# A change to a kernel

A Trainium2 kernel in raw Bass. Each change is traced through the code before it is run; then its result is given, and at the end why.

## The inputs

From the reference program:

~~~python
kernel_name = 'mk_xattn_seq_d1_seqx_r2_80a393'
~~~

The reference program's inputs, by name, type and shape:

~~~text
x: float32 [16, 512, 512]
ctx_1024: float32 [16, 512, 512]
L0_xattn_Wq: float32 [512, 512]
L0_xattn_bq: float32 [512]
L0_xattn_Wk: float32 [512, 512]
L0_xattn_bk: float32 [512]
L0_xattn_Wv: float32 [512, 512]
L0_xattn_bv: float32 [512]
L0_xattn_Wo: float32 [512, 512]
L0_xattn_bo: float32 [512]
L0_xattn_ln1_g: float32 [512]
L0_xattn_ln1_b: float32 [512]
L0_xattn_W1: float32 [512, 2048]
L0_xattn_b1: float32 [2048]
L0_xattn_W2: float32 [2048, 512]
L0_xattn_b2: float32 [512]
L0_xattn_ln2_g: float32 [512]
L0_xattn_ln2_b: float32 [512]
~~~

## The kernel

This version passes the check below. Parts that the changes do not touch are left out, as marked.

~~~python
import numpy as np
import concourse.bass as bass
from concourse import mybir
from contextlib import ExitStack
F32 = mybir.dt.float32
F32R = mybir.dt.float32r
BF16 = mybir.dt.bfloat16
U32 = mybir.dt.uint32
F16 = mybir.dt.float16
ALU = mybir.AluOpType
ACT = mybir.ActivationFunctionType
AX_X = mybir.AxisListType.X
P = 128
HEADS = 16
MASKED = -1e30
LN_EPS = 1e-5
# ... lines 17 to 22 stand in the diff
        self.n, self.parity = n, n % 2
def due(window, slot, slots, items, first, span=1):
    for back in range(BACK + 1):
        k = slot + slots * back - first
        if 0 <= k < span and 0 <= window - back < items:
            yield Item(window - back), k
def after_first(steps):
    return [(item, k) for item, k in steps if item.n]
def wait_for(eng, sem, per, item, c):
    if per * item.n + c > 0:
        eng.wait_ge(sem, per * item.n + c)
def side_by_side(first, second, start, pace):
    at = 0
    for _ in first:
        at += 1
        if at > start and (at - start) % pace == 0:
            next(second)
    for _ in second:
        pass
class Bounds:
    def __init__(self, nc, stack, w1, w2, b1, g1, be1):
        def sb(name, shape, dt=F32):
# ... lines 45 to 51 stand in the diff
            at = b1_cols + n * norm_cols
# ... lines 53 to 73 stand in the diff
    GROUPS = HEADS // 4
    HD = D // HEADS
    QT = S // P
    VW = 3 * HD + 2
    SLOTS = 12 * GROUPS
    SCALE = float(HD) ** -0.5
    PROB_BIAS = PROB_BITS * float(np.log(2.0))
    assert D == S == 512 and HD == 32 and B % 2 == 0 and B > BACK
# ... lines 82 to 92 left out
             ("k", 2), ("q", 2), ("k", 3), ("q", 3)]
    KQ_INDEX = {u: n for n, u in enumerate(u for u in UNITS if u[0] != "v")}
    GROUP_READY = {t: OUT + 4 * UNITS.index(("q", t)) + 1 for t in range(GROUPS)}
# ... lines 96 to 103 stand in the diff
    ST_UNITS = [((0, 0),), ((1, 0), (3, 3 * P)), ((2, 0),)]
    ST_WIDTH = [4 * P, 4 * P, 2 * P]
    FIRST = ("v", "c", "k", "q")
    FIRST_SPLITS = {at: [(w, j) for j in range(KT)] for w, at in (("k", LIN + 1), ("q", LIN + 5))}
    FIRST_TURN = [("v", j // 2) if j % 2 == 0 else ("c", j // 2) for j in range(2 * KT)]
    SHARED_MOVES = 2
    NCHUNK = 2 * KT
    CONSTS = 5 + 6 + 3 + 2
    RAW = KT
    PROBS = 4
    def sem(name):
        return stack.enter_context(nc.semaphore(name))
    with ExitStack() as held:
        def sb(name, shape, dt):
            return held.enter_context(nc.sbuf_tensor(name, shape, dt))
        with ExitStack() as place:
            place.enter_context(nc.sbuf_tensor("first_at", [P, 4, KT, S], F32))
# ... lines 121 to 126 left out
        W = {w: sb(f"w{w}", [P, 2, KT, D], F32R) for w in "vkq"}
        raw = sb("raw", [P, RAW, D], F32)
# ... lines 129 to 136 left out
        bias = {"k": sb("bk", [P, GROUPS], F32), "q": sb("bq", [P, GROUPS], F32)}
# ... lines 138 to 142 left out
        lin_ps = held.enter_context(nc.psum_tensor("lin_ps", [P, 2, 512], F32))
        max_ps = held.enter_context(nc.psum_tensor("max_ps", [P, 2, 512], F32))
        st_ps = held.enter_context(nc.psum_tensor("st_ps", [P, 2, 512], F32))
# ... lines 146 to 150 left out
    raw_loaded = [sem(f"raw_loaded{i}") for i in range(RAW)]
    hi_done = sem("hi_done")
    lo_done = sem("lo_done")
# ... lines 154 to 166 left out
    st_done = sem("st_done")
    exp_done = sem("exp_done")
    pl_done = sem("pl_done")
    pv_done = sem("pv_done")
    o_step = sem("o_step")
    o_out = sem("o_out")
    def chunk_of(kind, j):
        return {"c": 3 * KT, "x": 4 * KT}[kind] + j
# ... lines 175 to 178 left out
        for kind, j in chunks:
# ... lines 180 to 183 left out
        for part in range(3):
# ... lines 185 to 188 left out
    def sync(sp):
        sources = {"v": weights["v"], "c": cT[0], "k": weights["k"], "q": weights["q"]}
        for kind, j in FIRST_TURN + [(k, j) for k in "kq" for j in range(KT)]:
# ... lines 192 to 194 left out
            if (kind, j) == ("k", KT - 1):
                for w in "kq":
                    sp.dma_start(bias[w][:, :], biases[w]).then_inc(const_loaded, 16)
        for j in range(KT):
            sp.dma_start(raw[:, j, :], xT[0, j * P:(j + 1) * P, :]).then_inc(raw_loaded[j], 16)
# ... lines 200 to 202 left out
        for src, at in bounds.small_at:
            sp.dma_start(bounds.small[:, at], src).then_inc(bounds.small_loaded, 16)
        def source(a, item, j):
            return a[item.n, j * P:(j + 1) * P, :]
# ... lines 207 to 216 stand in the diff
                    sp.wait_ge(bounds.spread, 16)
                    sp.dma_start(raw[:, 0, :], bounds.rows.rearrange("p c -> (p c)").rearrange("(a n) -> a n", a=1)
                                 .to_broadcast([P, 4 * P])).then_inc(bounds.gathered, 16)
                for t in range(GROUPS):
                    for item, _ in due(window, s, SLOTS, B, GROUP_READY[t]):
                        wait_for(sp, lin_out, len(UNITS), item, UNITS.index(("q", t)) + 1)
                        wait_for(sp, st_done, SLOTS, item, 12 * t + 12 - SLOTS)
                        for n, (dst, src) in enumerate(heads_moves(t)):
                            if item.n == 0 and t < SHARED_MOVES and n % 2:
                                continue
                            sp.dma_start(dst, src).then_inc(heads_loaded[t], 16)
                if (window, s) == (B, FIRST_LOADS):
                    sp.wait_ge(lin_step, SLOTS * (B - 1) + 4 * UNITS.index(("v", QT - 1)) + 4)
                    for i in range(2):
                        sp.wait_ge(stored[i], 32 * GROUPS // 2)
# ... lines 232 to 235 left out
                for j in range(KT):
                    for item, _ in after_first(due(window, s, SLOTS, B, CTX_LOAD + j)):
                        src = source(cT, item, j)
# ... lines 239 to 244 stand in the diff
                        wait_for(sp, lo_done, NCHUNK, item, chunk_of("c", j) + 1)
                        sp.dma_start(raw[:, j, :], src).then_inc(raw_loaded[j], 16)
                for t in range(GROUPS):
                    for item, _ in due(window, s, SLOTS, B, PV_AT + 12 * t + 14):
                        f = t * P
                        dst = ctx_rows[item.n * S:(item.n + 1) * S, f:f + P]
                        dst = dst.rearrange("(q p) n -> p q n", p=P)
                        src = onorm[:, t % 2, :, :, :].rearrange("p q h d -> p q (h d)")
                        wait_for(sp, o_out, HEADS, item, 4 * t + 4)
                        sp.dma_start(dst[1:P, 0, :], src[1:P, 0, :]).then_inc(stored[t % 2], 16)
                        sp.dma_start(dst[:, 1:QT, :], src[:, 1:QT, :]).then_inc(stored[t % 2], 16)
# ... lines 256 to 264 left out
    def gpsimd(pool):
# ... lines 266 to 288 left out
        for window in range(B + BACK):
            for s in range(SLOTS):
                for item, k in due(window, s, SLOTS, B, ST_AT, SLOTS):
                    w = ST_WIDTH[k % 3]
                    wait_for(pool, exp_done, SLOTS, item, k + 1)
# ... lines 294 to 299 stand in the diff
            wait_for(act, raw_loaded[j], 48 if j < SCANS else 32, item, 16 if kind == "x" else 0)
            act.activation(acts[kind][:, 0, j, :], raw[:, j, :], ACT.Copy).then_inc(hi_done, 1)
        def split_first(n, loaded, src, parts):
            act.wait_ge(loaded, 16)
            act.activation(parts[:, 0, :], src, ACT.Copy).then_inc(hi_done, 1)
        first_split(FIRST_TURN, split_first)
        for window in range(B + BACK):
            for s in range(SLOTS):
# ... lines 308 to 343 left out
                for item, k in due(window, s, SLOTS, B, ST_AT, SLOTS):
# ... lines 345 to 348 left out
                    act.activation(probs[:, k % PROBS, 0:w], st_ps[:, k % 2, 0:w], ACT.Exp, bias=PROB_BIAS,
                                   scale=SCALE)
                    act.activation(prob_hi[:, k % 4, 0:w], st_ps[:, k % 2, 0:w], ACT.Exp, bias=PROB_BIAS,
                                   scale=SCALE
                                   ).then_inc(exp_done, 1)
                yield
    def vector(dve):
# ... lines 356 to 364 left out
        def scales(dve):
            w1, w2, b1, norm = (bounds.top[:, n:n + 1] for n in range(4))
            value, power, scale, evac = bounds.value, bounds.power, bounds.scale, bounds.evac
            dve.wait_ge(bounds.kept, B + 1)
            dve.tensor_scalar(value[:, 0:2], bounds.top[:, 0:2], 1e-12, None, ALU.max).then_inc(bounds.step, 1)
            dve.tensor_scalar(value[:, 2:3], norm, NORM_BOUND, 1e-12, ALU.mult, ALU.max).then_inc(bounds.step, 1)
            dve.tensor_scalar(evac[:, 0:1], norm, 2.0 * D, None, ALU.mult).then_inc(bounds.step, 1)
            dve.wait_ge(bounds.step, 3)
            dve.scalar_tensor_tensor(out=value[:, 3:4], in0=w1, scalar=evac[:, 0:1], in1=b1,
                                     op0=ALU.mult, op1=ALU.add).then_inc(bounds.step, 1)
            dve.wait_ge(bounds.step, 4)
            dve.tensor_scalar(value[:, 3:4], value[:, 3:4], 1e-12, None, ALU.max).then_inc(bounds.step, 1)
            dve.wait_ge(bounds.step, 5)
            dve.tensor_scalar(power[:, :].bitcast(U32), value[:, :].bitcast(U32), 0x7F800000, None, ALU.bitwise_and
                              ).then_inc(bounds.step, 1)
# ... lines 380 to 393 stand in the diff
                    first_split(FIRST_SPLITS.get(s, []), split_first)
                if (window, s) == (0, SLOTS - 1):
                    dve.wait_ge(bounds.small_loaded, 16 * len(bounds.small_at))
                    for column, at in ((2, bounds.b1_part), (3, bounds.norm_part)):
                        dve.tensor_reduce(bounds.top[:, column:column + 1], bounds.small[:, at], AX_X, ALU.max,
                                          apply_absolute_value=True).then_inc(bounds.seen, 1)
                for item, _ in due(window, s, SLOTS, B, SCAN_LOOK):
# ... lines 401 to 412 stand in the diff
                    dve.tensor_reduce(bounds.top[:, :], raw[:, 0, :].rearrange("p (r c) -> p c r", c=4), AX_X, ALU.max
                                      ).then_inc(bounds.kept, 1)
                    scales(dve)
                for h in range(HEADS):
                    t, i = h // 4, h % 4
                    o = o_ps[:, h % 2, 0:QT * VW].rearrange("p (q w) -> p q w", w=VW)
                    for item, _ in due(window, s, SLOTS, B, PV_AT + 3 * h + 3):
                        wait_for(dve, pv_done, SLOTS, item, 3 * h + 3)
# ... lines 421 to 499 left out
    def tensor(pe):
# ... lines 501 to 560 left out
        def values(window, s):
            for item, k in due(window, s, SLOTS, B, PV_AT, SLOTS):
# ... lines 563 to 568 left out
                for m, (kt, at) in enumerate(ST_UNITS[c]):
                    for q in range(kt, QT):
# ... lines 571 to 575 left out
                        last = pe.matmul(o[:, HD:3 * HD + 1], prob_lo[:, k % 4, col:col + P],
                                         v[:, HD:3 * HD + 1], start=False, stop=(c == 2),
                                         skip_group_check=True)
                last.then_inc(pv_done, 1)
        def masks(window, s, opens):
            for item, k in due(window, s, SLOTS, B, ST_AT, SLOTS):
                unit = ST_UNITS[k % 3]
                tiles = st_ps[:, k % 2, :].rearrange("p (c n) -> p c n", n=P)[:, 0:KT:unit[-1][1] // P or KT, :]
                if opens:
                    wait_for(pe, exp_done, SLOTS, item, k + 1 - 2)
                last = pe.matmul(tiles, identb[:, :], mask_k[:, 0:len(unit), :] if k % 3 else mask_k0[:, :, :],
# ... lines 587 to 589 left out
        for window in range(B + BACK):
# ... lines 591 to 604 left out
    programs = Programs(sync, gpsimd, scalar, vector, tensor)
    programs.full_slots = SLOTS * B
    programs.row_stores = 32 * GROUPS // 2
# ... lines 608 to 615 stand in the diff
    programs.o_read = (o_out, HEADS * B)
    return programs
class Programs:
# ... lines 619 to 622 left out
class Early:
    def __init__(self, nc, stack, d):
        self.RAW, self.U = 4, 2
        with ExitStack() as place:
            def sb(name, shape, dt=F32):
                return place.enter_context(nc.sbuf_tensor(name, shape, dt))
# ... lines 629 to 635 left out
        self.raw_loaded = [stack.enter_context(nc.semaphore(f"w_loaded{i}")) for i in range(self.RAW)]
        self.o_loaded = [stack.enter_context(nc.semaphore(f"o_loaded{u}")) for u in range(self.U)]
        self.x_loaded = stack.enter_context(nc.semaphore("x_loaded"))
# ... lines 639 to 641 left out
    def load_blocks(self, sp, u, rows, loaded):
        for b in range(P // 32):
            src = rows.rearrange("(a t) (j b f) -> b t j a f", t=32, f=32, b=P // 32)[b]
            dst = self.o_in[32 * b:32 * b + 32, u, :].rearrange("t (j a f) -> t j a f", f=32, a=P // 32)
# ... lines 646 to 650 left out
    def load_first(self, sp, ctx_rows, x, wo, columns):
        T = self.U * P
# ... lines 653 to 655 left out
        for tile, src in columns:
            sp.dma_start(tile[:, :], src).then_inc(self.columns_loaded, 16)
    def load_vectors(self, sp, vectors):
        for names, loaded in ((FRONT_VECTORS, self.front_loaded), (BACK_VECTORS, self.back_loaded)):
            for v in names:
                src = vectors[v].rearrange("(a n) -> a n", a=1)
                sp.dma_start(self.vec[v][:, :], src.to_broadcast([P, src.shape[1]])).then_inc(loaded, 16)
def feed(nc, stack, ctx_rows, x, wo, w1, w2, b1c, bvc, early, out, bounds, before):
    N, D = x.shape
    FF = w1.shape[1]
    KT, FT = D // P, FF // P
    U = early.U
    T = U * P
    CHUNKS = N // T
    SLOTS = FT
    assert early.RAW == KT
    assert D == 512 and FT == 16 and N % T == 0 and CHUNKS % 2 == 0 and CHUNKS > BACK
    LOAD = 0
    ADD_BO = 2
    OTR = 2
    PROJ = 5
    RES = 7
# ... lines 678 to 690 stand in the diff
    raw_loaded, o_loaded, x_loaded = early.raw_loaded, early.o_loaded, early.x_loaded
    front_loaded, back_loaded = early.front_loaded, early.back_loaded
    x1_rows = nc.dram_tensor("x1_rows", [T, D], F32, kind="Internal").ap()
    with ExitStack() as held:
        def sb(name, shape, dt=F32):
            return held.enter_context(nc.sbuf_tensor(name, shape, dt))
# ... lines 697 to 703 stand in the diff
        W1 = sb("W1", [P, 2, KT, FF], F16)
        x1_halves = sb("x1_halves", [P, 2, 2, KT, T], F16)
# ... lines 706 to 717 stand in the diff
        gate = sb("gate", [P, 2, 1])
        sd = sb("sd", [P, 2, U])
        ve = sb("ve", [P, 2, U])
# ... lines 721 to 727 stand in the diff
    bv_hi = sem("bv_hi")
    bv_lo = sem("bv_lo")
    bv_done = sem("bv_done")
# ... lines 731 to 743 left out
    ln_sd = [sem("ln1_sd"), sem("ln2_sd")]
    ln_scaled = [sem("ln1_scaled"), sem("ln2_scaled")]
    ln_out = [sem("ln1_out"), sem("ln2_out")]
# ... lines 747 to 777 stand in the diff
        def token_rows(a, item):
            return a[item.n * T:(item.n + 1) * T, :]
        for window in range(CHUNKS + BACK):
            for s in range(SLOTS):
                for item, _ in after_first(due(window, s, SLOTS, CHUNKS, LOAD)):
# ... lines 783 to 785 left out
                    for i in range(2):
                        sp.wait_ge(early.stored[i], before.row_stores * (item.n // 2 + 1))
# ... lines 788 to 801 left out
                for item, _ in due(window, s, SLOTS, CHUNKS, STORE):
                    dst = token_rows(out, item).rearrange("(u p) n -> p u n", p=P)
# ... lines 804 to 807 left out
    def gpsimd(pool):
        for window in range(CHUNKS + BACK):
            for s in range(SLOTS):
                for u in range(U):
                    if (window, s) == (0, BV_AT + 2 + u):
                        pool.wait_ge(x_loaded, 16)
                        pool.wait_ge(bo_step, 3)
                        pool.tensor_tensor(x_in[:, u, :], x_in[:, u, :], (vec["bo"] if u else bo_row0)[:, :], ALU.add
                                           ).then_inc(bo_added, 1)
                    for item, _ in after_first(due(window, s, SLOTS, CHUNKS, ADD_BO + u)):
                        wait_for(pool, x_loaded, 16, item, 16)
                        added = vec["bo"] if u or item.parity else bo_row0
                        pool.tensor_tensor(x_in[:, u, :], x_in[:, u, :], added[:, :], ALU.add
                                           ).then_inc(bo_added, 1)
                    for item, _ in due(window, s, SLOTS, CHUNKS, X1_TURN + u):
                        wait_for(pool, x1_stored[u], 16, item, 16)
                        if item.n == 0:
# ... lines 825 to 830 stand in the diff
            wait_for(act, ln_var[norm], 1, item, 1)
            act.activation(sd[:, norm, :], ve[:, norm, :], ACT.Sqrt).then_inc(ln_sd[norm], 1)
        for window in range(CHUNKS + BACK):
            for s in range(SLOTS):
                for kind, at in ((0, OTR), (1, X1_TURN)):
                    for u in range(U):
                        for item, _ in due(window, s, SLOTS, CHUNKS, at + (1 + 2 * u, u)[kind]):
                            n = U * kind + u
                            both = turned[:, item.parity, :, :, u * P:(u + 1) * P]
# ... lines 840 to 846 left out
                            else:
                                wait_for(act, ctx_turned, U, item, u + 1)
                                if item.n == 0 and u == 0:
                                    act.wait_ge(*before.outputs_staged)
# ... lines 851 to 853 left out
                            act.activation(both[:, 0, :, :], block_turned[:, :, :], ACT.Copy).then_inc(turned_hi, 1)
                if (window, s) == (0, OTR + 1):
                    act.wait_ge(early.columns_loaded, 32)
                    act.activation(bv_parts[:, 0, :, :], bvc[:, :].unsqueeze(2).to_broadcast([P, KT, P]), ACT.Copy
                                   ).then_inc(bv_hi, 1)
                for n in weights_due(window, s):
                    act.wait_ge(raw_loaded[n % RAW], 16 * (n // RAW + 1))
# ... lines 861 to 873 stand in the diff
                for item, _ in due(window, s, SLOTS, CHUNKS, RES2 + 1):
                    root(1, item)
# ... lines 876 to 889 stand in the diff
            dve.bn_stats(stats[:, norm, u, :], tile).then_inc(ln_step[norm], 1)
        def variance(norm, item, tiles):
            wait_for(dve, ln_step[norm], LNS, item, U)
# ... lines 893 to 896 left out
            dve.tensor_scalar(ve[:, norm, :], mv[:, norm, :, 1], LN_EPS, None, ALU.add).then_inc(ln_var[norm], 1)
            for u, tile in enumerate(tiles):
# ... lines 899 to 901 left out
        def normalise(norm, item, tiles):
# ... lines 903 to 914 left out
            for u, tile in enumerate(tiles):
                wait_for(dve, ln_scaled[norm], U, item, u + 1)
                dve.scalar_tensor_tensor(out=tile, in0=tile, scalar=z[:, u:u + 1],
                                         in1=vec[f"be{norm + 1}"][:, :], op0=ALU.mult, op1=ALU.add
                                         ).then_inc(ln_out[norm], 1)
        for window in range(CHUNKS + BACK):
            for s in range(SLOTS):
                if (window, s) == (0, OTR):
                    dve.wait_ge(*before.v_read)
# ... lines 924 to 930 stand in the diff
                    dve.wait_ge(bo_step, 1)
                    dve.tensor_copy(bo_row0[0:1, :], vec["bo"][0:1, :]).then_inc(bo_step, 1)
                    dve.wait_ge(bo_step, 2)
                    dve.tensor_tensor(vec["bo"][:, :], front[:, 1, :], vec["bo"][:, :], ALU.add
                                      ).then_inc(bo_step, 1)
                for kind, at in ((0, OTR), (1, X1_TURN)):
                    for u in range(U):
                        for item, _ in due(window, s, SLOTS, CHUNKS, at + (2 * u, u)[kind]):
# ... lines 939 to 943 left out
                for kind, at in ((0, OTR), (1, X1_TURN)):
                    for u in range(U):
                        for item, _ in due(window, s, SLOTS, CHUNKS, at + (1 + 2 * u, u)[kind]):
                            n = U * kind + u
                            wait_for(dve, turned_hi, 2 * U, item, n + 1)
                            if kind:
                                both = x1_halves[:, item.parity, :, :, u * P:(u + 1) * P]
                                dve.scalar_tensor_tensor(out=both[:, 1, :, :], in0=block_turned[:, :, :],
                                                         scalar=scale_x1, in1=both[:, 0, :, :], op0=ALU.mult,
                                                         op1=ALU.subtract).then_inc(turned_lo, 1)
                                continue
                            both = turned[:, item.parity, :, :, u * P:(u + 1) * P]
                            dve.tensor_tensor(both[:, 1, :, :], block_turned[:, :, :], both[:, 0, :, :], ALU.subtract
                                              ).then_inc(turned_lo, 1)
                if (window, s) == (0, OTR + 1):
                    dve.wait_ge(bv_hi, 1)
                    dve.tensor_tensor(bv_parts[:, 1, :, :], bvc[:, :].unsqueeze(2).to_broadcast([P, KT, P]),
# ... lines 961 to 979 stand in the diff
                        statistics(0, item, u, tile)
                        if u == U - 1:
# ... lines 982 to 1006 stand in the diff
            for s in range(SLOTS):
                if (window, s) == (0, BV_AT):
                    pe.wait_ge(bv_lo, 1)
                    pe.wait_ge(*before.lin_read)
                    pe.wait_ge(w_lo, KT)
                    for j in range(KT):
                        for m, (aa, aw) in enumerate(((0, 0), (0, 1), (1, 0))):
                            last = pe.matmul(front[:, 1, :], bv_parts[:, aa, j, :], Wo[:, aw, j, :],
                                             start=(j == 0 and m == 0), stop=(j == KT - 1 and m == 2))
                    last.then_inc(bv_done, 1)
                for u in range(U):
                    for item, half in due(window, s, SLOTS, CHUNKS, PROJ + 2 * u, 2):
# ... lines 1019 to 1025 left out
                        for j in range(half * KT // 2, (half + 1) * KT // 2):
                            for m, (aa, aw) in enumerate(((0, 0), (0, 1), (1, 0))):
                                last = pe.matmul(front[:, u, :], turned[:, item.parity, aa, j, u * P:(u + 1) * P],
# ... lines 1029 to 1032 left out
                for item, f in due(window, s, SLOTS, CHUNKS, FFN1, FT):
                    if f == 0:
                        wait_for(pe, turned_lo, 2 * U, item, 2 * U)
                    if item.n == 0:
                        pe.wait_ge(w_lo, w1_chunks(f))
                        if f == 0:
                            pe.wait_ge(*before.max_read)
                    wait_for(pe, h_out, FT, item, f + 1 - 2)
                    for j in range(KT):
                        for m, (aw, aa) in enumerate(((0, 0), (0, 1), (1, 0))):
                            last = pe.matmul(h_ps[:, f % 2, 0:T], W1[:, aw, j, f * P:(f + 1) * P],
# ... lines 1044 to 1062 stand in the diff
INPUTS = ["xT", "cT", "x", "Wq", "Wk", "Wv", "Wo", "W1", "W2", "bq", "bk", "bv", "b1",
          "bo", "g1", "be1", "b2", "g2", "be2"]
FEED_AFTER = 38
FEED_PACE = 2
def build(nc, a, out):
    tokens, d = a["x"].shape
    ctx_rows = nc.dram_tensor("ctx_rows", [tokens, d], F32, kind="Internal").ap()
    vectors = {v: a[v] for v in FRONT_VECTORS + BACK_VECTORS}
    with ExitStack() as stack:
        bounds = Bounds(nc, stack, a["W1"], a["W2"], a["b1"], a["g1"], a["be1"])
# ... lines 1073 to 1120 left out
~~~

## The check

Each version is built for the chip and then run in the instruction-level simulator with its race detector on. The run must end, and the outputs must be finite and agree with the reference within bounds. A version can fail by a data race, a semaphore race, a deadlock, NaN or inf, wrong values, a read of memory that it has not written, or a refusal by the build. The simulator fills memory that was never written with NaN and refuses most reads of bytes that still belong to an earlier tile.

## Change 1, to the kernel above

~~~diff
--- before.py
+++ after.py
@@ -17,6 +17,7 @@
 PROB_BITS = 10
 NORM_BOUND = 24.0
 HALF_TOP = 16384.0
+SUM_TOP = 8192.0
 BACK = 2
 class Item:
     def __init__(self, n):
@@ -45,7 +46,9 @@
             return stack.enter_context(nc.sbuf_tensor(name, shape, dt))
         def sem(name):
             return stack.enter_context(nc.semaphore(name))
-        self.large = [w1.rearrange("r (c n) -> (r c) n", n=512), w2.rearrange("r (c n) -> (r c) n", n=512)]
+        self.w1, self.w2 = (w.rearrange("r (c n) -> (r c) n", n=512) for w in (w1, w2))
+        self.pairs = w2.shape[0] // (2 * P)
+        self.mixed_w2 = nc.dram_tensor("mixed_w2", [P, self.pairs, 7, 256], F32, kind="Internal").ap()
         b1_cols, norm_cols = b1.shape[1], g1.shape[0] // P
         self.small_at = [(b1, slice(0, b1_cols))]
         for n, v in enumerate((g1, be1)):
@@ -53,21 +56,29 @@
             self.small_at.append((v.rearrange("(p n) -> p n", p=P), slice(at, at + norm_cols)))
         self.b1_part, self.norm_part = slice(0, b1_cols), slice(b1_cols, b1_cols + 2 * norm_cols)
         self.small = sb("scan_small", [P, b1_cols + 2 * norm_cols])
-        self.part = sb("scan_part", [P, 2])
+        self.part = sb("scan_part", [P, 1])
         self.top = sb("scan_top", [P, 4])
         self.value = sb("scale_value", [P, 4])
         self.power = sb("scale_power", [P, 4])
         self.scale = sb("scale", [P, 4])
         self.evac = sb("scale_evac", [P, 4])
+        self.less = sb("scale_less", [P, 1])
         self.rows = nc.dram_tensor("scan_rows", [P, 4], F32, kind="Internal").ap()
         self.cleared = sem("scan_cleared")
         self.small_loaded = sem("scan_small_loaded")
         self.seen = sem("scan_seen")
+        self.mixed = sem("w2_mixed")
+        self.mix_stored = sem("w2_mix_stored")
         self.kept = sem("scan_kept")
         self.spread = sem("scan_spread")
         self.gathered = sem("scan_gathered")
         self.step = sem("scale_step")
         self.ready = sem("scales_ready")
+    def tiles(self, step):
+        w, k = (self.w2, step) if step < self.pairs else (self.w1, step - self.pairs)
+        return [w[(2 * k + n) * P:(2 * k + n + 1) * P, :] for n in (1, 0)]
+    def column(self, step):
+        return 1 if step < self.pairs else 0
 def attention(nc, stack, xT, cT, weights, biases, ctx_rows, stored, load_first, load_vectors, bounds):
     B, D, S = xT.shape
     KT = D // P
@@ -96,8 +107,11 @@
     FIRST_LOADS = LIN + 4 * UNITS.index(("v", QT - 1)) + 5 - SLOTS
     VECTOR_LOADS = GROUP_READY[GROUPS - 1] - SLOTS + 1
     SCAN_LOAD = 44
-    SCAN_LOOK = SLOTS + 6
-    SCANS = len(bounds.large)
+    SCAN_LOOK = SLOTS + 3
+    SUMS = SLOTS + 1
+    DIFFS = SLOTS + 4
+    MIX_STORE = SLOTS + 7
+    SCANS = 2
     MAX_UNITS = [(0, (0, 1, 2, 3)), (1, (0, 1)), (1, (2, 3)), (2, (0,)), (2, (1,)), (2, (2,)), (2, (3,)),
                  (3, (0,)), (3, (1,)), (3, (2,)), (3, (3,))]
     NMAX = len(MAX_UNITS)
@@ -207,10 +221,16 @@
         for window in range(B + BACK):
             for s in range(SLOTS):
                 for item, _ in due(window, s, SLOTS, B, SCAN_LOAD):
-                    for n in range(SCANS):
-                        src = bounds.large[n][item.n * P:(item.n + 1) * P, :]
+                    for n, src in enumerate(bounds.tiles(item.n)):
                         wait_for(sp, lo_done, NCHUNK, item, chunk_of("x", n) + 1)
                         sp.dma_start(raw[:, n, :], src).then_inc(raw_loaded[n], 16)
+                for item, _ in due(window, s, SLOTS, B, MIX_STORE):
+                    if item.n < bounds.pairs:
+                        blocks = raw[:, :, :].rearrange("p i (h n) -> p (i h) n", n=256)
+                        wait_for(sp, bounds.mixed, 4, item, 4)
+                        for at, src in ((slice(0, 2), blocks[:, 0:4:3, :]), (slice(2, 4), blocks[:, 1:3, :]),
+                                        (slice(4, 7), blocks[:, 4:7, :])):
+                            sp.dma_start(bounds.mixed_w2[:, item.n, at, :], src).then_inc(bounds.mix_stored, 16)
                 if (window, s) == (B, SCAN_LOOK - SLOTS + 2):
                     sp.wait_ge(bounds.kept, B)
                     sp.dma_start(bounds.rows, bounds.top[:, :]).then_inc(bounds.spread, 16)
@@ -239,6 +259,8 @@
                         wait_for(sp, lo_done, NCHUNK, item, chunk_of("x", j) + 1 - NCHUNK)
                         if j < SCANS:
                             wait_for(sp, bounds.seen, SCANS, item, 2)
+                        if item.n <= bounds.pairs:
+                            wait_for(sp, bounds.mix_stored, 48, item, 0)
                         sp.dma_start(raw[:, j, :], src).then_inc(raw_loaded[j], 16)
                     for item, _ in after_first(due(window, s, SLOTS, B, X_LOAD + 2 * j)):
                         src = source(xT, item, j)
@@ -294,6 +316,25 @@
                     wait_for(pool, pv_done, SLOTS, item, k + 1 - 4)
                     pool.tensor_tensor(prob_lo[:, k % 4, 0:w], probs[:, k % PROBS, 0:w],
                                        prob_hi[:, k % 4, 0:w], ALU.subtract).then_inc(pl_done, 1)
+                for item, n in due(window, s, SLOTS, B, SUMS, 2):
+                    if item.n < bounds.pairs:
+                        b = raw[:, :, :].rearrange("p i (h n) -> p (i h) n", n=256)
+                        for i in range(SCANS):
+                            wait_for(pool, raw_loaded[i], 48, item, 32)
+                        wait_for(pool, lo_done, NCHUNK, item, chunk_of("x", KT - 1) + 1)
+                        if n == 0:
+                            pool.tensor_tensor(b[:, 4:6, :], b[:, 0:3:2, :], b[:, 1:4:2, :], ALU.add
+                                               ).then_inc(bounds.mixed, 1)
+                        else:
+                            pool.tensor_tensor(b[:, 6, :], b[:, 1, :], b[:, 2, :], ALU.add).then_inc(bounds.mixed, 1)
+                for item, n in due(window, s, SLOTS, B, DIFFS, 2):
+                    if item.n < bounds.pairs:
+                        b = raw[:, :, :].rearrange("p i (h n) -> p (i h) n", n=256)
+                        wait_for(pool, bounds.seen, SCANS, item, SCANS + 2)
+                        wait_for(pool, bounds.mixed, 4, item, 2)
+                        out, less = ((0, 2), (3, 1))[n]
+                        pool.tensor_tensor(b[:, out, :], b[:, out, :], b[:, less, :], ALU.subtract
+                                           ).then_inc(bounds.mixed, 1)
                 yield
     def scalar(act):
         def split(item, kind, j):
@@ -380,14 +421,16 @@
             dve.wait_ge(bounds.step, 6)
             dve.reciprocal(scale[:, :], power[:, :]).then_inc(bounds.step, 1)
             dve.wait_ge(bounds.step, 7)
-            dve.tensor_scalar(scale[:, :], scale[:, :], HALF_TOP, None, ALU.mult).then_inc(bounds.step, 1)
-            dve.wait_ge(bounds.step, 8)
+            dve.tensor_scalar(scale[:, 0:4:2], scale[:, 0:4:2], HALF_TOP, None, ALU.mult).then_inc(bounds.step, 1)
+            dve.tensor_scalar(scale[:, 1:4:2], scale[:, 1:4:2], SUM_TOP, None, ALU.mult).then_inc(bounds.step, 1)
+            dve.wait_ge(bounds.step, 9)
             dve.tensor_tensor(evac[:, 0:1], scale[:, 0:1], scale[:, 2:3], ALU.mult).then_inc(bounds.step, 1)
             dve.tensor_tensor(evac[:, 1:2], scale[:, 1:2], scale[:, 3:4], ALU.mult).then_inc(bounds.step, 1)
-            dve.wait_ge(bounds.step, 10)
+            dve.wait_ge(bounds.step, 11)
             dve.reciprocal(evac[:, 2:4], evac[:, 0:2]).then_inc(bounds.step, 1)
-            dve.wait_ge(bounds.step, 11)
+            dve.wait_ge(bounds.step, 12)
             dve.tensor_tensor(evac[:, 0:1], evac[:, 2:3], scale[:, 3:4], ALU.mult).then_inc(bounds.ready, 1)
+            dve.tensor_scalar(bounds.less[:, :], evac[:, 3:4], -1.0, None, ALU.mult).then_inc(bounds.ready, 1)
         for window in range(B + BACK):
             for s in range(SLOTS):
                 if window == 0:
@@ -401,12 +444,12 @@
                     for n in range(SCANS):
                         wait_for(dve, raw_loaded[n], 48, item, 32)
                     wait_for(dve, bounds.kept, 1, item, 0)
-                    dve.tensor_reduce(bounds.part[:, :], raw[:, 0:SCANS, :], AX_X, ALU.max,
+                    dve.tensor_reduce(bounds.part[:, :], raw[:, 0:SCANS, :].rearrange("p i n -> p (i n)"), AX_X, ALU.max,
                                       apply_absolute_value=True).then_inc(bounds.seen, SCANS)
                     wait_for(dve, bounds.seen, SCANS, item, SCANS + 2)
                     if item.n == 0:
                         dve.wait_ge(bounds.cleared, 1)
-                    top = bounds.top[:, 0:SCANS]
+                    top = bounds.top[:, bounds.column(item.n):bounds.column(item.n) + 1]
                     dve.tensor_tensor(top, top, bounds.part[:, :], ALU.max).then_inc(bounds.kept, 1)
                 if (window, s) == (B, SCAN_LOOK - SLOTS + 10):
                     dve.wait_ge(bounds.gathered, 16)
@@ -608,8 +651,8 @@
     programs.inputs_read = (lin_step, SLOTS * B)
     programs.outputs_staged = (heads_loaded[GROUPS - 1], 192 * B)
     programs.v_read = (pv_done, SLOTS * (B - 1))
-    programs.first_heads_read = (st_done, SLOTS * (B - 1) + SLOTS // 2)
-    programs.heads_read = (st_done, SLOTS * (B - 1) + 3 * SLOTS // 4)
+    programs.heads_read = [(st_done, SLOTS * (B - 1) + 12 * (t + 1)) for t in range(GROUPS)]
+    programs.probs_read = (pv_done, SLOTS * B)
     programs.lin_read = (lin_out, len(UNITS) * B)
     programs.max_read = (max_read, NMAX * GROUPS * B)
     programs.st_read = (exp_done, SLOTS * B)
@@ -678,13 +721,16 @@
     NORM1 = 10
     X1_TURN = 14
     FFN1 = 16
-    FFN2 = FFN1 + 4
+    FFN2 = FFN1 + 6
     RES2 = FFN2 + FT
     STORE = RES2 + 4
     W1Q = FF // 512
     RAW = early.RAW
-    HS = 8
-    HF = 4
+    PAIRS = FT // 2
+    PRODUCTS = 7
+    HALVES = ((0, 1, 2, 3), (4, 5, 6))
+    HS = 4
+    HF = 2
     def sem(name):
         return stack.enter_context(nc.semaphore(name))
     raw, o_in, x_in, vec = early.raw, early.o_in, early.x_in, early.vec
@@ -697,7 +743,8 @@
         def skip(name, nbytes):
             sb(name, [P, nbytes], mybir.dt.uint8)
         Wo = sb("Wo", [P, 2, KT, D], F32R)
-        skip("at_vectors", 16384)
+        skip("at_vectors", 12288)
+        y = sb("y", [P, U, D])
         turned = sb("turned", [P, 2, 2, KT, T], F32R)
         skip("over_probs", 16384)
         skip("at_early", 16384)
@@ -706,12 +753,11 @@
         x1 = sb("x1", [P, 2, U, D])
         block_turned = sb("block_turned", [P, KT, P])
         bo_row0 = sb("bo_row0", [P, D])
-        skip("over_V", 25088 - 12288 + 2048)
-        W2 = sb("W2", [P, 2, FT, D], F16)
-        hs = sb("hs", [P, HS, 2, T], F16)
-        hf = sb("hf", [P, HF, T])
-        y = sb("y", [P, U, D])
-        skip("over_rest", 16384 + 9216)
+        hs = sb("hs", [P, HS, 2, PRODUCTS, P], F16)
+        skip("over_V", 25088 - 12288 + 2048 - 14336)
+        hf = sb("hf", [P, HF, PRODUCTS + 2, P])
+        W2 = sb("W2", [P, PAIRS, 2, PRODUCTS, 256], F16)
+        skip("over_rest", 65536 + 9216 - 9216 - 57344)
         b1s = sb("b1s", [P, FT])
         stats = sb("stats", [P, 2, U, 6])
         mv = sb("mv", [P, 2, U, 2])
@@ -721,7 +767,7 @@
         rs = sb("rs", [P, 2, 3, U])
         front = held.enter_context(nc.psum_tensor("front", [P, 2, 512], F32))
         h_ps = held.enter_context(nc.psum_tensor("h_ps", [P, 2, 512], F32))
-        acc = held.enter_context(nc.psum_tensor("acc", [P, 2, U, 512], F32))
+        acc = held.enter_context(nc.psum_tensor("acc", [P, 4, 512], F32))
     w_hi = sem("w_hi")
     w_lo = sem("w_lo")
     b1_scaled = sem("b1_scaled")
@@ -747,31 +793,53 @@
     b2_added = sem("b2_added")
     h_done = sem("h_done")
     h_out = sem("h_out")
+    h_mixed = sem("h_mixed")
+    h_hi = sem("h_hi")
     h_lo = sem("h_lo")
     ffn_done = sem("ffn_done")
-    y_done = sem("y_done")
+    y_part = sem("y_part")
     y_stored = sem("y_stored")
-    chunks = [(wo.rearrange("(k p) n -> k p n", p=P)[j], Wo[:, :, j, :]) for j in range(KT)]
-    for q in range(W1Q):
-        chunks += [(w1[j * P:(j + 1) * P, q * 512:(q + 1) * 512], W1[:, :, j, q * 512:(q + 1) * 512])
-                   for j in range(KT)]
-        chunks += [(w2.rearrange("(k p) n -> k p n", p=P)[f], W2[:, :, f, :])
-                   for f in range(q * FT // W1Q, (q + 1) * FT // W1Q)]
+    wo_chunks = [(wo.rearrange("(k p) n -> k p n", p=P)[j], Wo[:, :, j, :]) for j in range(KT)]
+    w1_at = [(w1[j * P:(j + 1) * P, q * 512:(q + 1) * 512], W1[:, :, j, q * 512:(q + 1) * 512])
+             for q in range(W1Q) for j in range(KT)]
+    mixed = bounds.mixed_w2.rearrange("p a m n -> p (a m n)")
+    blocks = W2[:, :, :, :, :].rearrange("p a h m n -> p (a h m) n")
+    w2_at = []
+    for c in range(PAIRS * PRODUCTS // 2):
+        at, end = (2 * PRODUCTS * (g // PRODUCTS) + g % PRODUCTS for g in (2 * c, 2 * c + 1))
+        parts = [blocks[:, n + at:n + end + 1:end - at, :] for n in (0, PRODUCTS)]
+        w2_at.append((mixed[:, c * 512:(c + 1) * 512], parts))
+    order = [("w1", n) for n in range(8)] + [("w2", n) for n in range(4)] + [("w1", n) for n in range(8, 12)]
+    order += [("w2", n) for n in range(4, 11)] + [("w1", n) for n in range(12, 16)]
+    order += [("w2", n) for n in range(11, len(w2_at))]
+    chunks = wo_chunks + [{"w1": w1_at, "w2": w2_at}[w][n] for w, n in order]
     def w1_chunks(f):
-        q = f // (FT // W1Q)
-        return KT + q * (KT + FT // W1Q) + KT
-    def w2_chunks(f):
-        return w1_chunks(f) + f % (FT // W1Q) + 1
+        return KT + order.index(("w1", 4 * (f // (FT // W1Q)) + KT - 1)) + 1
+    def w2_chunks(p):
+        return KT + order.index(("w2", (PRODUCTS * (p + 1) - 1) // 2)) + 1
+    def heads_group(n):
+        last = 2 * n + 1
+        end = 9216 + 7168 * (last // PRODUCTS) + 512 * (PRODUCTS + last % PRODUCTS + 1)
+        return min((end - 1) // 16384, 3)
     def split_slot(n):
-        return n if n < KT else PROJ + (n - KT) * 3 // 4
+        return n if n < KT else PROJ + (n - KT) * 2 // 3
+    def part_of(n, part):
+        if n >= KT and order[n - KT][0] == "w2":
+            return chunks[n][1][part]
+        return chunks[n][1][:, part, :]
+    def raw_of(n):
+        if n >= KT and order[n - KT][0] == "w2":
+            return raw[:, n % RAW, :].rearrange("p (h n) -> p h n", h=2)
+        return raw[:, n % RAW, :]
     def weights_due(window, slot):
         if window < BACK:
             return [n for n in range(len(chunks)) if split_slot(n) == slot + SLOTS * window]
         return []
     LNS = 2 * U + 5
     scale_w1, scale_w2, scale_x1, scale_h = (bounds.scale[:, n:n + 1] for n in range(4))
-    h_evac, y_evac = bounds.evac[:, 0:1], bounds.evac[:, 3:4]
-    weight_scale = [None] * KT + ([scale_w1] * KT + [scale_w2] * (FT // W1Q)) * W1Q
+    h_evac, y_evac, y_less = bounds.evac[:, 0:1], bounds.evac[:, 3:4], bounds.less[:, 0:1]
+    weight_scale = [None] * KT + [{"w1": scale_w1, "w2": scale_w2}[w] for w, _ in order]
+    acc_products = acc[:, :, :].rearrange("p b (h n) -> p (b h) n", h=2)
     BV_AT = PROJ - 1
     bv_parts = turned[:, 1, :, :, 0:P]
     def sync(sp):
@@ -825,6 +893,15 @@
                             pool.wait_ge(back_loaded, 16 * len(BACK_VECTORS))
                         t = x1[:, item.parity, u, :]
                         pool.tensor_tensor(t, t, vec["b2"][:, :], ALU.add).then_inc(b2_added, 1)
+                for item, k in due(window, s, SLOTS, CHUNKS, FFN1 + 2, FT):
+                    if k % 2 == 0:
+                        p = k // 2
+                        h = hf[:, p % HF, :, :]
+                        wait_for(pool, h_out, FT, item, 2 * p + 2)
+                        pool.tensor_tensor(h[:, 3:5, :], h[:, 2:9:6, :], h[:, 0:2, :], ALU.add).then_inc(h_mixed, 1)
+                        pool.tensor_tensor(h[:, 5:7, :], h[:, 0:9:8, :], h[:, 1:3, :], ALU.subtract
+                                           ).then_inc(h_mixed, 1)
+                        pool.tensor_tensor(h[:, 7, :], h[:, 1, :], h[:, 2, :], ALU.add).then_inc(h_mixed, 1)
                 yield
     def scalar(act):
         def root(norm, item):
@@ -861,13 +938,15 @@
                     if n == 0:
                         act.wait_ge(*before.inputs_read)
                     if n == KT:
-                        act.wait_ge(bounds.ready, 1)
-                    if n == 2 * KT:
-                        act.wait_ge(*before.first_heads_read)
+                        act.wait_ge(bounds.ready, 2)
+                    if n >= KT and order[n - KT][0] == "w2":
+                        act.wait_ge(*before.heads_read[heads_group(order[n - KT][1])])
+                    if n == len(chunks) - 1:
+                        act.wait_ge(*before.o_read)
                     if n < KT:
-                        act.activation(chunks[n][1][:, 0, :], raw[:, n % RAW, :], ACT.Copy).then_inc(w_hi, 1)
+                        act.activation(part_of(n, 0), raw[:, n % RAW, :], ACT.Copy).then_inc(w_hi, 1)
                     else:
-                        act.activation(chunks[n][1][:, 0, :], raw[:, n % RAW, :], ACT.Copy, scale=weight_scale[n]
+                        act.activation(part_of(n, 0), raw_of(n), ACT.Copy, scale=weight_scale[n]
                                        ).then_inc(w_hi, 1)
                 for item, _ in due(window, s, SLOTS, CHUNKS, NORM1):
                     root(0, item)
@@ -876,14 +955,22 @@
                 for item, f in due(window, s, SLOTS, CHUNKS, FFN1, FT):
                     if item.n == 0 and f == 0:
                         act.wait_ge(b1_scaled, 1)
-                        act.wait_ge(*before.heads_read)
+                        act.wait_ge(*before.heads_read[0])
+                    p = f // 2
                     wait_for(act, h_done, FT, item, f + 1)
-                    wait_for(act, h_lo, FT, item, f + 1 - HF)
-                    wait_for(act, ffn_done, FT, item, f + 1 - HS)
-                    act.activation(hf[:, f % HF, :], h_ps[:, f % 2, 0:T], ACT.Relu,
-                                   bias=b1s[:, f:f + 1], scale=h_evac)
-                    act.activation(hs[:, f % HS, 0, :], h_ps[:, f % 2, 0:T], ACT.Relu,
+                    wait_for(act, h_lo, PAIRS, item, p + 1 - HF)
+                    to = hf[:, p % HF, 0:2, :] if f % 2 else hf[:, p % HF, 2:9:6, :]
+                    act.activation(to, h_ps[:, f % 2, 0:T].rearrange("p (u n) -> p u n", u=U), ACT.Relu,
                                    bias=b1s[:, f:f + 1], scale=h_evac).then_inc(h_out, 1)
+                for item, k in due(window, s, SLOTS, CHUNKS, FFN1 + 3, FT):
+                    if k % 2 == 0:
+                        p = k // 2
+                        if item.n == 0 and p == 0:
+                            act.wait_ge(*before.probs_read)
+                        wait_for(act, h_mixed, 3 * PAIRS, item, 3 * p + 3)
+                        wait_for(act, ffn_done, FT, item, 2 * (p + 1 - HS))
+                        act.activation(hs[:, p % HS, 0, :, :], hf[:, p % HF, 1:1 + PRODUCTS, :], ACT.Copy
+                                       ).then_inc(h_hi, 1)
                 yield
     def vector(dve):
         def statistics(norm, item, u, tile):
@@ -924,7 +1011,7 @@
                 if (window, s) == (0, BV_AT + 1):
                     dve.wait_ge(front_loaded, 16 * len(FRONT_VECTORS))
                     dve.wait_ge(early.columns_loaded, 32)
-                    dve.wait_ge(bounds.ready, 1)
+                    dve.wait_ge(bounds.ready, 2)
                     dve.tensor_scalar(b1s[:, :], b1c[:, :], scale_h, None, ALU.mult).then_inc(b1_scaled, 1)
                     dve.wait_ge(bv_done, 1)
                     dve.tensor_tensor(bo_row0[:, :], front[:, 1, :], vec["bo"][:, :], ALU.add).then_inc(bo_step, 1)
@@ -961,19 +1048,18 @@
                                       bv_parts[:, 0, :, :], ALU.subtract).then_inc(bv_lo, 1)
                 for n in weights_due(window, s):
                     dve.wait_ge(w_hi, n + 1)
-                    dst = chunks[n][1]
                     if n < KT:
-                        dve.tensor_tensor(dst[:, 1, :], raw[:, n % RAW, :], dst[:, 0, :], ALU.subtract
+                        dve.tensor_tensor(part_of(n, 1), raw[:, n % RAW, :], part_of(n, 0), ALU.subtract
                                           ).then_inc(w_lo, 1)
                     else:
-                        dve.scalar_tensor_tensor(out=dst[:, 1, :], in0=raw[:, n % RAW, :], scalar=weight_scale[n],
-                                                 in1=dst[:, 0, :], op0=ALU.mult, op1=ALU.subtract
+                        dve.scalar_tensor_tensor(out=part_of(n, 1), in0=raw_of(n), scalar=weight_scale[n],
+                                                 in1=part_of(n, 0), op0=ALU.mult, op1=ALU.subtract
                                                  ).then_inc(w_lo, 1)
                 for u in range(U):
                     for item, _ in due(window, s, SLOTS, CHUNKS, RES + 2 * u):
                         wait_for(dve, proj_done, U, item, u + 1)
                         wait_for(dve, bo_added, U, item, u + 1)
-                        wait_for(dve, y_done, U, item, -U)
+                        wait_for(dve, y_part, 6, item, -6)
                         tile = x1[:, item.parity, u, :]
                         dve.tensor_tensor(tile, front[:, u, :], x_in[:, u, :], ALU.add).then_inc(res_done, 1)
                         wait_for(dve, res_done, U, item, u + 1)
@@ -982,25 +1068,43 @@
                             variance(0, item, [x1[:, item.parity, v, :] for v in range(U)])
                 for item, _ in due(window, s, SLOTS, CHUNKS, NORM1):
                     normalise(0, item, [x1[:, item.parity, u, :] for u in range(U)])
+                for item, _ in due(window, s, SLOTS, CHUNKS, RES2 - 1):
+                    whole, product = y[:, :, :].rearrange("p u (h n) -> p (u h) n", h=2), acc_products
+                    wait_for(dve, ffn_done, FT, item, FT - 1)
+                    wait_for(dve, y_stored, 16, item, 0)
+                    for u in range(U):
+                        wait_for(dve, b2_added, U, item, u + 1)
+                        dve.scalar_tensor_tensor(out=y[:, u, :], in0=acc[:, 0, :], scalar=y_evac,
+                                                 in1=x1[:, item.parity, u, :], op0=ALU.mult, op1=ALU.add
+                                                 ).then_inc(y_part, 1)
+                    wait_for(dve, y_part, 6, item, 2)
+                    for at, factor in ((slice(1, 3), y_evac), (slice(0, 4, 3), y_less)):
+                        dve.scalar_tensor_tensor(out=whole[:, at, :], in0=product[:, 2:4, :], scalar=factor,
+                                                 in1=whole[:, at, :], op0=ALU.mult, op1=ALU.add).then_inc(y_part, 1)
                 for item, _ in due(window, s, SLOTS, CHUNKS, RES2):
                     if item.n == 0:
                         dve.wait_ge(back_loaded, 16 * len(BACK_VECTORS))
+                    diagonal = y[:, :, :].rearrange("p u (h n) -> p (u h) n", h=2)[:, 0:4:3, :]
+                    wait_for(dve, ffn_done, FT, item, FT)
+                    wait_for(dve, y_part, 6, item, 4)
+                    dve.scalar_tensor_tensor(out=diagonal, in0=acc_products[:, 4:6, :], scalar=y_evac,
+                                             in1=diagonal, op0=ALU.mult, op1=ALU.add).then_inc(y_part, 1)
+                    wait_for(dve, y_part, 6, item, 5)
+                    dve.scalar_tensor_tensor(out=diagonal, in0=acc_products[:, 6, :].unsqueeze(1).to_broadcast([P, 2, 256]),
+                                             scalar=y_evac, in1=diagonal, op0=ALU.mult, op1=ALU.add
+                                             ).then_inc(y_part, 1)
+                    wait_for(dve, y_part, 6, item, 6)
                     for u in range(U):
-                        wait_for(dve, ffn_done, FT, item, FT)
-                        wait_for(dve, b2_added, U, item, u + 1)
-                        wait_for(dve, y_stored, 16, item, 0)
-                        dve.scalar_tensor_tensor(out=y[:, u, :], in0=acc[:, item.parity, u, :], scalar=y_evac,
-                                                 in1=x1[:, item.parity, u, :], op0=ALU.mult, op1=ALU.add
-                                                 ).then_inc(y_done, 1)
-                        wait_for(dve, y_done, U, item, u + 1)
                         statistics(1, item, u, y[:, u, :])
                     variance(1, item, [y[:, u, :] for u in range(U)])
                 for item, _ in due(window, s, SLOTS, CHUNKS, RES2 + 1):
                     normalise(1, item, [y[:, u, :] for u in range(U)])
-                for item, f in due(window, s, SLOTS, CHUNKS, FFN1 + 1, FT):
-                    wait_for(dve, h_out, FT, item, f + 1)
-                    dve.tensor_tensor(hs[:, f % HS, 1, :], hf[:, f % HF, :], hs[:, f % HS, 0, :], ALU.subtract
-                                      ).then_inc(h_lo, 1)
+                for item, k in due(window, s, SLOTS, CHUNKS, FFN1 + 3, FT):
+                    if k % 2 == 0:
+                        p = k // 2
+                        wait_for(dve, h_hi, PAIRS, item, p + 1)
+                        dve.tensor_tensor(hs[:, p % HS, 1, :, :], hf[:, p % HF, 1:1 + PRODUCTS, :],
+                                          hs[:, p % HS, 0, :, :], ALU.subtract).then_inc(h_lo, 1)
                 yield
     def tensor(pe):
         for window in range(CHUNKS + BACK):
@@ -1044,19 +1148,21 @@
                                              x1_halves[:, item.parity, aa, j, :], start=(j == 0 and m == 0),
                                              stop=(j == KT - 1 and m == 2))
                     last.then_inc(h_done, 1)
-                for item, f in due(window, s, SLOTS, CHUNKS, FFN2, FT):
-                    if f == 0:
-                        wait_for(pe, y_done, U, item, -U)
-                    if f == 0 and item.n < 2:
-                        pe.wait_ge(*(before.st_read, before.o_read)[item.n])
-                    if item.n == 0:
-                        pe.wait_ge(w_lo, w2_chunks(f))
-                    wait_for(pe, h_lo, FT, item, f + 1)
-                    for u in range(U):
+                for item, k in due(window, s, SLOTS, CHUNKS, FFN2, FT):
+                    p, half = k // 2, k % 2
+                    if p == 0:
+                        wait_for(pe, y_part, 6, item, (4, 6)[half] - 6)
+                        if item.n == 0:
+                            pe.wait_ge(*(before.st_read, before.o_read)[half])
+                    if item.n == 0 and half == 0:
+                        pe.wait_ge(w_lo, w2_chunks(p))
+                    if half == 0:
+                        wait_for(pe, h_lo, PAIRS, item, p + 1)
+                    for n in HALVES[half]:
                         for m, (aa, aw) in enumerate(((0, 0), (0, 1), (1, 0))):
-                            last = pe.matmul(acc[:, item.parity, u, :], hs[:, f % HS, aa, u * P:(u + 1) * P],
-                                             W2[:, aw, f, :], start=(f == 0 and m == 0),
-                                             stop=(f == FT - 1 and m == 2))
+                            last = pe.matmul(acc_products[:, n, :], hs[:, p % HS, aa, n, :], W2[:, p, aw, n, :],
+                                             start=(p == 0 and m == 0 and n % 2 == 0),
+                                             stop=(p == PAIRS - 1 and m == 2), skip_group_check=True)
                     last.then_inc(ffn_done, 1)
                 yield
     return Programs(sync, gpsimd, scalar, vector, tensor)
~~~

### Trace

1. The hunks, in order.
 - Constants and `Bounds`: `SUM_TOP`; w2 and w1 tiles by step; DRAM `mixed_w2` [128, 8, 7, 256]; `part` [P,1]; `less`; semaphores `mixed` and `mix_stored`.
 - Attention slots: `SCAN_LOOK`, `SUMS`, `DIFFS`, `MIX_STORE`. sp stores mixed blocks and gates context loads. Pool makes sums and differences in `raw`.
 - `scales`: step counts, `less`, second `ready`. The look reduces into one column.
 - `Programs`: `heads_read` list, `probs_read`.
 - Feed: `FFN2` = 22, `HS`, `HF`, layout of `y`, `hs`, `hf`, `W2`; `acc` [P,4,512]; `order`, `chunks`, `split_slot`, `weights_due`.
 - Pool mixes h; act writes `hf` and `hs` high; DVE writes lows and combines `y`; PE makes 7 products per pair.

2. Scan tiles. w2 has 2048 rows, so `pairs` = 8. Both weights give 16 tiles, two per step, so 16 steps. Step 0 reads w2 row blocks 1 then 0, step 7 blocks 15 and 14, step 8 w1 blocks 1 and 0. With b0..b3 = B21, B22, B11, B12, the first Pool sum writes b4 = B21+B22 and b5 = B11+B12, the second b6 = B22+B11. The differences write b0 = B21-B11 and b3 = B12-B22.

3. Do the differences overwrite data that a sum or the look still needs? They wait `mixed` at 4n+2, both sums, and `seen` at 2n+4. `seen` holds 2 from the small parts plus 2 per look, so item 0 needs 4, after its own look. Sums write raw 2 and 3 only after `lo_done` of the last x chunk. The store waits `mixed` 4n+4. Closed by those counts.

4. Are the sums overwritten before they are stored? A context load of item n, n from 1 to 8, waits `mix_stored` 48n, which is three stores for each of items 0..n-1. The store is issued on the same sp program at window n, slot 7, so `CTX_LOAD` must not lie below slot 7. Its definition is left out; nothing can be concluded there.

5. `scales`: step 7 after the reciprocal, two scale writes give 9, two products 11, reciprocal 12, each matched by its wait. `ready` reaches 2, and the printed readers wait for 2. Sums double the magnitude, and 8192 against 16384 allows for that: a value below twice its power scales below 16384, and a sum below 32768, inside fp16.

6. Layout bytes. Old tail: 14848+32768+8192+4096+4096+25600 = 89600. New: `hs` 14336, skip 512, `hf` 9216, `W2` 57344, skip 8192, total 89600. 12288+4096 replaces 16384 for `y`. The total does not grow. The attention tiles under the 1024 bytes of `W2` past the 65536-byte heads region are not printed; only the last chunk reaches them, behind `o_read`.

7. `order` and `chunks`. `len(w2_at)` = 8*7//2 = 28, and `w1_at` has 16. The order is 8 w1, 4 w2, 4 w1, 7 w2, 4 w1, 17 w2: 44 entries. With four Wo chunks there are 48, numbered 0 to 47. Pair-crossing chunk c=3 has g = 6, 7, at = 6, end = 14, slice 6:15:8, two blocks; legal, and its low slice is 13:22:8.

8. When is each chunk split? `split_slot(n)` is n for n < 4, else 5 + (n-4)*2//3. First: n=4 gives 5. Middle: n=24 gives 5+40//3 = 18, window 1 slot 2. Late: n=44 gives 5+80//3 = 31, window 1 slot 15. n=45 gives 5+82//3 = 32; n=46 gives 5+84//3 = 33; n=47 gives 5+86//3 = 33.

9. Does anything emit slots 32 and 33? `weights_due` says `if window < BACK`, and `BACK = 2`, with `SLOTS = FT` = 16. Windows 0 and 1 cover slot + 16*window from 0 to 31. For window 2 the function returns an empty list. Chunks 45, 46 and 47 are therefore split by neither act nor DVE. Before the change the largest n-KT was 31, giving 5+31*3//4 = 28, which fitted. The final values are `w_hi` = 45 and `w_lo` = 45. The `if n == len(chunks) - 1` wait on `o_read` is never emitted either.

10. Who waits for more? On PE, `if item.n == 0 and half == 0: pe.wait_ge(w_lo, w2_chunks(p))`. For p=0, chunk (7-1)//2 = 3 is at order index 11, so 4+11+1 = 16. For p=6, chunk (49-1)//2 = 24; w2 number 11 sits at index 27, so 24 sits at 40, and the wait is 45: met exactly. For p=7, chunk (56-1)//2 = 27 is at index 43, and the wait is 48. `w_lo` stops at 45. Nothing printed increments `w_lo` outside the `weights_due` loop.

11. Is the p=7 wait reached? k=14 of item 0 is at slot 22+14 = 36, window 2 slot 4, and `CHUNKS + BACK` windows include it. PE stops there. `ffn_done` for item 0 has had 14 increments; DVE's `wait_for(dve, ffn_done, FT, item, FT - 1)` needs 15, so DVE stops, no `y` is made and the output is never stored.

12. Remaining places. The h products: `hf` rows 2 and 8 take even f, rows 0 and 1 odd f. Pool sums and differences give rows 3 to 7, and `1:8` supplies seven products. Act's `hf` write waits `h_lo` p+1-2, after both `h_mixed` and the high copy. `hs` waits `ffn_done` 2(p-3), the pair four back. These close.

13. Accumulator: products 2b and 2b+1 share bank b in disjoint column halves, and only the even one starts. The Trainium skill's PSUM page says the start clears the whole bank's bits, so the odd one's first write overwrites, and it is issued afterwards. Products 0..3 wait `y_part` 6n-2 and 4..6 wait 6n, so item 1 waits until item 0 has been read, four and six steps. Closed.

14. Weighing. The missing three splits hold on every schedule: the PE wait for 48 against a final 45 can never be met. The hidden attention aliases and `CTX_LOAD` could only add a possible earlier fault. The forecast is a hang in the second FFN matmul of the first chunk, at pair 7.

Verdict before the run: it deadlocks (chance of passing: 3 in 100).

### Result

The version deadlocked.

~~~text
DeadlockException: Deadlock detected!
simulate(): machine quiescent with 17 timeline(s) still parked — deadlock:
  core 0 I-11881: parked on SemWait { wait: SyncWait { sync_type: semaphore, id: 201, ant_name: Some("h_done"), wait_mode: sem_ge_imm, wait_value: Some(22), wait_reg: None }, receive_overhead_ns: 4 }
  core 0 I-20137: parked on SemWait { wait: SyncWait { sync_type: semaphore, id: 206, ant_name: Some("ffn_done"), wait_mode: sem_ge_imm, wait_value: Some(15), wait_reg: None }, receive_overhead_ns: 11 }
  core 0 I-2045: parked on SemWait { wait: SyncWait { sync_type: semaphore, id: 199, ant_name: Some("ln2_out"), wait_mode: sem_ge_imm, wait_value: Some(2), wait_reg: None }, receive_overhead_ns: 0 }
  core 0 I-37336: parked on SemWait { wait: SyncWait { sync_type: semaphore, id: 171, ant_name: Some("w_lo"), wait_mode: sem_ge_imm, wait_value: Some(48), wait_reg: None }, receive_overhead_ns: 12 }
  core 0 I-5483: parked on SemWait { wait: SyncWait { sync_type: semaphore, id: 202, ant_name: Some("h_out"), wait_mode: sem_ge_imm, wait_value: Some(22), wait_reg: None }, receive_overhead_ns: 35 }
[cut]
~~~

## Trying a fix

Steps 8 to 10 found this fault. The message's w_lo wait of 48 is w2_chunks(7); chunks 45 to 47 fall in slots 32 and 33, outside `window < BACK`. The ffn_done wait of 15 is step 11's. A repair can emit both slots; window 2 precedes use at slot 36.

~~~diff
--- before.py
+++ after.py
@@ -833,5 +833,5 @@
         return raw[:, n % RAW, :]
     def weights_due(window, slot):
-        if window < BACK:
+        if window <= BACK:
             return [n for n in range(len(chunks)) if split_slot(n) == slot + SLOTS * window]
         return []
~~~

Window 2 now emits chunk 45 at slot 32 and chunks 46 and 47 at slot 33, so w_hi and w_lo reach 48 before pair 7 at slot 36. Earlier chunks keep their slots, and the last one regains its wait on o_read. No space changes. The risk lies in left-out raw loads and mixed_w2 gating, and in values or overlaps in the second FFN half that the hang hid; the printed counts there close. Chance of passing: 77 in 100.

The patched version passed the check.

The run confirms that with slots 32 and 33 emitted every wait is met and the outputs agree; the patched version was not run on a chip. The patch cures the fault, since act and DVE now do the missing splits, and it gives up no part of the change. A smaller factor in `split_slot` would be another place for a repair; it was not run. That the left-out raw loads feed the three chunks was a guess, which the pass bears out.

## Why change 1 failed

The deciding rule is that a wait needs enough increments in the program itself, and it follows from the code. Before the change the last chunk fell in slot 28, so the guard at two windows of 16 slots left nothing out. The Trainium skill's page on debugging hangs lists unsatisfiable semaphore waits as a cause of real hangs, so a chip would hang too (not run).

The trace in hindsight. The forecast was right. Step 9 decided it, by setting the slots of step 8 against the guard, and step 10 added the threshold that the final count cannot reach. Both recount. Step 1 lists `weights_due` among what the hunks change, but the diff prints it only as context: the guard stayed as it was while the chunks and their spacing changed. Step 4 left open where `CTX_LOAD` stands, and step 6 which attention tiles lie under the end of `W2`; both rested on left-out lines. The patched version keeps those lines and passes, so the checker finds neither at fault; that settles nothing about the chip.

To carry over. When a change adds work items or alters the pace at which they are spread over slots, compute the slot of the last item and check that the guard on the emitting loop still covers it. Then compare the final semaphore count with the largest wait.
